# A change to a kernel

A Trainium2 kernel in raw Bass. Each change is traced through the code before it is run; then its result is given, and at the end why.

## The inputs

From the reference program:

~~~python
kernel_name = 'mk_vit_tower_d1_tok_img256_r4_a581df'
~~~

The reference program's inputs, by name, type and shape:

~~~text
x: float32 [16, 3, 224, 224]
L0_tok_W_embed: float32 [192, 64]
L0_tok_b_embed: float32 [64]
L0_tok_W_gcn: float32 [3, 64, 64]
L0_tok_b_gcn: float32 [3, 64]
L0_tok_W_out: float32 [64, 64]
L0_tok_b_out: float32 [64]
L0_tok_edge_index: int32 [2, 3024]
L0_attn_Win: float32 [64, 64]
L0_attn_bin_: float32 [64]
L0_attn_Wout: float32 [64, 64]
L0_attn_bout: float32 [64]
L0_attn_A: float32 [4, 64, 64]
L0_attn_Bm: float32 [4, 64, 64]
L0_attn_Cm: float32 [4, 64, 64]
L0_attn_Dm: float32 [4, 64, 64]
L0_ffn_attention_mask: float32 [8, 1, 1, 1024]
L0_ffn_wr: float32 [64, 1]
L0_ffn_br: float32 [1]
L0_ffn_w1: float32 [64, 256]
L0_ffn_b1: float32 [256]
L0_ffn_w2: float32 [256, 64]
L0_ffn_b2: float32 [64]
~~~

## The kernel

This version passes the check below. Parts that the changes do not touch are left out, as marked.

~~~python
from contextlib import ExitStack
import concourse.bass as bass
from concourse import mybir
F32 = mybir.dt.float32
BF16 = mybir.dt.bfloat16
I32 = mybir.dt.int32
ALU = mybir.AluOpType
ACT = mybir.ActivationFunctionType
AX = mybir.AxisListType
NB = 16
NP = NB // 2
HP = NP // 2
GRID = 28
N = GRID * GRID
TT = 112
NT = N // TT
HN = N // 2
CH = 64
LC = 28
NCH = N // LC
NG = 3
NL = 4
# ... lines 23 to 26 left out
QB = CH + 1
LEVELS = 5
KK = N // 2 - 1
UNITS = 2 * NT
# ... lines 31 to 40 stand in the diff
          c_ident, c_tri, c_sum, c_pos, c_digit, c_edges, c_band, c_deg, out):
    ctx = ExitStack()
    with ctx:
        def sb(name, shape, dt=F32):
            return ctx.enter_context(nc.sbuf_tensor(name, shape, dt))
        def sem(name):
            return ctx.enter_context(nc.semaphore(name))
        PS = ctx.enter_context(nc.psum_tensor("PS", [128, 8, 512], F32))
        TOK = NT * NB * CH
        UC = sb("UC", [128, NP, N])
        UCF = UC[:, :, :].rearrange("p g n -> p (g n)")
        BIG = sb("BIG", [128, 2 * TOK])
        T = BIG[0:TT, 0:TOK].rearrange("p (k b c) -> p k b c", k=NT, b=NB)
        RES = BIG[0:TT, TOK:].rearrange("p (k b c) -> p k b c", k=NT, b=NB)
        HW = BIG[0:TT, 0:TOK].rearrange("p (k g m) -> p k g m", k=NT, g=NP)
# ... lines 56 to 58 left out
        CM = sb("CM", [128, NT * N])
# ... lines 60 to 79 left out
        XTB = sb("XTB", [128, 2 * 3 * HN])
# ... lines 81 to 86 left out
        GEL = XTB[0:TT, 0:1024].rearrange("p (s c) -> p s c", s=2)
        R = sb("R", [128, NL, LC, QB])
        RF = R[:, :, :, :].rearrange("p l q c -> p (l q c)")
        W1 = RF[:, 0:512].rearrange("p (q m) -> p q m", q=4)
        W2 = RF[:, 512:1024].rearrange("p (q m) -> p q m", q=4)
        WR = RF[:, 1024:2048].rearrange("p (g d b) -> p g d b", g=NP, d=8)
# ... lines 93 to 101 left out
        SUMM = sb("SUMM", [128, 129])
# ... lines 103 to 107 left out
        WL = sb("WL", [128, 3, 128])
        BIAS = sb("BIAS", [128, 10])
        BROW = sb("BROW", [TT, 5, CH])
# ... lines 111 to 122 left out
        WROW = CM[:, 0:N]
# ... lines 124 to 127 left out
        CNT = sb("CNT", [128, 2])
        PREF = sb("PREF", [128, 2], I32)
        WTOK = sb("WTOK", [TT, NT, NB])
        GEB = sb("GEB", [TT, 2, NT, NB], BF16)
        GSUM = sb("GSUM", [TT, NB])
# ... lines 133 to 139 left out
        wr_set = sem("wr_set")
        zeroed = sem("zeroed")
# ... lines 142 to 172 left out
        tok_ev = sem("tok_ev")
        gel_used = sem("gel_used")
        t_ready = sem("t_ready")
        tp_mm = sem("tp_mm")
        uc_ready = sem("uc_ready")
        toep = sem("toep")
        taps_in = sem("taps_in")
# ... lines 180 to 187 left out
        mean_set = sem("mean_set")
        t_ready_p = sem("t_ready_p")
        res_b = sem("res_b")
        r_mm = sem("r_mm")
        cnt_rd = sem("cnt_rd")
        rad_mm = sem("rad_mm")
        msk_rd = sem("msk_rd")
        msk_mm = sem("msk_mm")
        f_mm = sem("f_mm")
# ... lines 197 to 202 stand in the diff
        prep, level_end = [], []
        def bank():
            return PS[:, 4 + len(prep) % 4, :]
        def product(mms, copies, after):
# ... lines 207 to 211 left out
        def layers(ap):
            return ap.rearrange("p (l c) -> p l c", l=NL)
        def blocks(dst, src):
            return [(dst(slice(64 * a, 64 * a + 64), a), src(slice(64 * a, 64 * a + 64))) for a in range(2)]
        def build_prep():
            b = bank()
            product([(b[0:64, l:l + 1], PAR[:, 2, l, 0:64], ONES[0:64, 128:129]) for l in range(NL)],
                    [(Q[l][:, 0, CH:QB], b[0:64, l:l + 1]) for l in range(NL)], -1)
            b = bank()
            product([(b[0:64, 64 * l:64 * l + 64], PAR[:, 0, l, 0:64], IDENT[0:64, 0:64]) for l in range(NL)],
# ... lines 222 to 280 left out
        def prep_level(i):
            lo = level_end[i - 1] if 0 < i <= len(level_end) else 0
# ... lines 283 to 287 left out
        halves = [slice(0, 64), slice(64, 128)]
# ... lines 289 to 294 left out
        par_loads += [(WIO[:, j, 64 * a:64 * a + 64], w) for j, w in enumerate((w_in, w_out)) for a in range(2)]
        wts_loads = [(POS[:, :], c_pos)]
        for s in halves:
            wts_loads += [
                (WE[s, :, s], w_embed.rearrange("(c q) m -> q c m", c=3)), (BIAS[s, 0:1], b_embed.unsqueeze(1)),
                (WG[s, :, s], w_gcn.rearrange("l c m -> c l m")), (BIAS[s, 1:4], b_gcn.rearrange("l c -> c l")),
                (WL[s, 0, s], w_tok), (BIAS[s, 4:8], b1.rearrange("(q c) -> c q", c=64)), (BIAS[s, 9:10], wr),
            ]
        late_loads = [
            (tri_f, c_tri), (SUMM[:, :], c_sum), (DIG[:, :], c_digit),
            (BROW[:, 0, :], b_tok.partition_broadcast(TT)), (BROW[:, 1, :], b_in.partition_broadcast(TT)),
            (BROW[:, 2, :], b_out.partition_broadcast(TT)), (BROW[:, 3, :], b2.partition_broadcast(TT)),
# ... lines 307 to 313 stand in the diff
                eng.wait_ge(t_ready_p, (2 * q + h) * (NT - DVE_N) + k - DVE_N + 1)
        ACT_E, DVE_E, POOL_E = [0, 2], [1], [3]
        def permuted(eng, e):
            n = e // 4
            if e % 4 in ACT_E:
                eng.wait_ge(perm_a, 2 * n + ACT_E.index(e % 4) + 1)
            elif e % 4 in DVE_E:
# ... lines 321 to 323 left out
        def permute(eng, copy, e, done):
# ... lines 325 to 329 left out
            copy(XP[:, e % 4, :, :].rearrange("p g (a j) -> p g a j", a=16),
                 src[:, GH * (e % 2):GH * (e % 2) + GH]).then_inc(done, 1)
        @block.sync
        def _(sp):
# ... lines 334 to 343 left out
            sp.wait_ge(zeroed, 1)
# ... lines 345 to 350 left out
            for l in range(NL):
                if l > 0:
                    sp.wait_ge(sconv_mm, 2 * l)
                else:
                    sp.wait_ge(zeroed, 3)
                    sp.wait_ge(pre_ev, NPREP)
                for a, s in enumerate(halves):
                    sp.dma_start(RW[s, :, 64 * a:64 * a + 64], R[s, l, :, 0:CH]).then_inc(taps_in, 16)
            sp.wait_ge(zeroed, 4)
# ... lines 360 to 362 left out
            for g in range(NP):
                sp.wait_ge(o_done, g + 1)
                for a in range(2):
                    sp.dma_start(out_v[:, :, 2 * g + a, :], T[:, :, 2 * g + a, :]).then_inc(stored, 16)
            sp.wait_ge(stored, 16 * NB)
        @block.tensor
        def _(pe):
            mm = nc.tensor.matmul
# ... lines 371 to 377 left out
            pe.wait_ge(zeroed, 2)
            pe.wait_ge(flag_mm, 1)
            mm(PS[0:1, 5, 0:1], ONES[0:EP, 0:1], NE_[:, 0:1], start=True, stop=True).then_inc(flag_mm, 1)
# ... lines 381 to 449 left out
            def hidden(l):
                for h in range(2):
                    if l > 0:
                        pe.wait_ge(h_ready, (l - 1) * NP + HP * (h + 1))
# ... lines 454 to 461 left out
            def aggregate(l, sparse):
                for g in range(NP):
                    n = l * NP + g
                    pe.wait_ge(hw_ev, l * UNITS + (g // HP + 1) * NT)
                    if n >= 2:
                        pe.wait_ge(agg_sc, n - 1)
                    for s in range(2):
                        started = False
                        for k in range(NT):
                            lo, hi = (max(TT * k - GRID, HN * s), min(TT * k + TT + GRID, HN * s + HN)) if sparse else \
# ... lines 472 to 474 left out
                            w = BAND[:, lo - TT * k + GRID:hi - TT * k + GRID] if sparse else ADJ[:, k, lo:hi]
                            last = mm(PS[:, 4 + 2 * (n % 2) + s, lo - HN * s:hi - HN * s], HW[:, k, g, :], w,
# ... lines 477 to 485 left out
            def tok_stage(s, w, h, ready):
                for k in range(NT):
                    n = s * UNITS + h * NT + k
                    ready(k)
                    if n >= 2:
                        pe.wait_ge(tok_ev, n - 1)
                    for g in range(HP):
                        last = mm(PS[0:TT, n % 2, 128 * g:128 * g + 128], UC[:, HP * h + g, TT * k:TT * k + TT],
                                  w, start=True, stop=True)
# ... lines 495 to 503 stand in the diff
                        pe.wait_ge(uc_ready, n - 1)
                    for g in range(HP):
                        last = nc.tensor.transpose(PS[:, 2 + n % 2, TT * g:TT * g + TT],
                                                   T[:, k, 8 * h + 2 * g:8 * h + 2 * g + 2, :], IDENT[0:TT, 0:TT])
# ... lines 508 to 523 stand in the diff
                    last = mm(PS[:, 6, 0:TT], RW[:, p, :], UCF[:, HP * N * h + LC - 1 - p:HP * N * (h + 1):LC],
                              start=(p == 0), stop=(p == LC - 1))
                    if p == LC - 1:
                        last.then_inc(sconv_mm, 1)
            def output_taps(s, p0, p1):
                l, h = s // 2, s % 2
                for p in range(p0, min(p1, LC)):
                    if p == 0:
                        pe.wait_ge(toep, l + 1)
                        if s > 1:
                            pe.wait_ge(zt_ev, s - 1)
                    last = mm(PS[0:64, 4 + h, 0:TT], RZ[:, p, 0:64], UCF[:, HP * N * h + LC - 1 - p:HP * N * (h + 1):LC],
# ... lines 536 to 538 left out
            def scan(s, r):
                sh = 1 << (r - 1)
                pe.wait_ge(scan_ev, (LEVELS + 1) * s + r)
                o = PS[:, 6 + r % 2, 0:TT].rearrange("p (g c) -> p g c", g=HP)
                mm(o, IDENT[:, :], SC[:, (r - 1) % 2, :, 1:LC + 1], start=True, stop=True)
                mm(o[:, :, sh:LC], SWS[:, s // 2, r - 1, :], SC[:, (r - 1) % 2, :, 1:LC + 1 - sh],
                   start=False, stop=True, skip_group_check=True).then_inc(scan_mm, 1)
            def z_states(s):
                pe.wait_ge(scan_ev, (LEVELS + 1) * (s + 1))
                mm(PS[0:64, 4 + s % 2, 0:TT], SWO[:, s // 2, :], SXF, start=False, stop=True,
                   skip_group_check=True).then_inc(z_mm, 1)
            def z_tokens(s):
                pe.wait_ge(z_ev, s + 1)
                zv = ZS[:, :, :].rearrange("p a (g k c) -> p c k g a", g=HP, c=4)
                for c in range(4):
                    last = mm(PS[0:TT, 4 + s % 2, 128:128 + 8 * NT], EJ[:, c, :], zv[:, c], start=(c == 0), stop=(c == 3))
                last.then_inc(zt_mm, 1)
            def advance(s):
                for r in range(1, LEVELS + 1):
# ... lines 558 to 568 stand in the diff
                pe.wait_ge(tok_ev, n - 1)
                for g in range(HP):
# ... lines 571 to 596 stand in the diff
                o = PS[0:TT, 7, 0:NT * NB].rearrange("p (k b) -> p k b", k=NT)
                mm(o, TRI[:, 0:TT], GEB[:, 1, :, :], start=True, stop=True)
                for k in range(NT - 1):
                    mm(o[:, k + 1:NT, :], TRI[:, TT:2 * TT],
                       GEB[:, 1, k:k + 1, :].broadcast_to([TT, NT - 1 - k, NB]), start=False, stop=True,
                       skip_group_check=True)
                mm(o, TRI[:, TT:2 * TT], GSB[:, :].unsqueeze(1).broadcast_to([TT, NT, NB]), start=False, stop=True,
                   skip_group_check=True).then_inc(msk_mm, 1)
            def up(g, q):
                for s in range(2):
                    n = 8 * g + 2 * q + s
# ... lines 608 to 614 stand in the diff
                n = 2 * g + s
# ... lines 616 to 656 stand in the diff
                if e + 2 < HALVES and (e + 2) % 4 in ACT_E:
                    permute(act, nc.scalar.copy, e + 2, perm_a)
                if e < 0:
# ... lines 660 to 662 left out
                for q in (0, 2):
                    act.wait_ge(emb_t, 3 * e + q + 1)
                    n = 5 if q < 2 else 4
                    nc.scalar.copy(XT[:, e % 2, :, 5 * q:5 * q + n, :],
                                   PS[:, q, 0:84 * n].rearrange("p (g c i) -> p c g i", g=n, c=3)).then_inc(emb_tv, 1)
            for l in range(NG):
                for g in range(NP):
                    n = l * NP + g
                    act.wait_ge(agg_sc, n + 1)
                    nc.scalar.activation(UC[:, g, :], AGG[:, n % 2, :], ACT.Relu,
# ... lines 673 to 686 stand in the diff
                else:
                    act.wait_ge(scan_mm, LEVELS * s + r)
                src = PS[:, 6 + r % 2, 0:TT].rearrange("p (g c) -> p g c", g=HP)
                if r < LEVELS:
                    nc.scalar.copy(SC[:, r % 2, :, 1:LC + 1], src).then_inc(scan_ev, 1)
                else:
                    nc.scalar.copy(SX[:, :, 1:LC], src[:, :, 0:LC - 1]).then_inc(scan_ev, 1)
            def z_out(s):
                act.wait_ge(z_mm, s + 1)
                for a in range(2):
                    rows = slice(32 * a, 32 * a + 32)
                    ins = nc.scalar.copy(ZS[rows, a, :], PS[rows, 4 + s % 2, 0:TT])
                ins.then_inc(z_ev, 1)
            def z_tokens(s):
                act.wait_ge(zt_mm, s + 1)
                if s > 1:
                    act.wait_ge(tok_ev, 2 * UNITS + (s - 1) * NT)
                nc.scalar.copy(ZT[:, s % 2, :, :].rearrange("p k b -> p (k b)"),
                               PS[0:TT, 4 + s % 2, 128:128 + 8 * NT]).then_inc(zt_ev, 1)
            def advance(s):
# ... lines 707 to 717 stand in the diff
                act.wait_ge(tok_mm, n + 1)
                if u >= 2:
                    act.wait_ge(gel_used, u - 1)
                for b in range(8):
                    ins = nc.scalar.activation(GEL[:, n % 2, CH * b:CH * b + CH], PS[0:TT, n % 2, CH * b:CH * b + CH],
                                               ACT.Gelu, bias=ZT[:, s % 2, k, b:b + 1])
# ... lines 724 to 737 stand in the diff
                for q in range(4):
                    for s in range(2):
                        n = 8 * g + 2 * q + s
# ... lines 741 to 750 stand in the diff
            def link(ins):
                chain[0] += 1
                ins.then_inc(pool_ch, 1)
                pool.wait_ge(pool_ch, chain[0])
            g_ = nc.gpsimd
            g_.memset(ONES[:, 0:128], 1.0)
            g_.memset(ONES[:, 128:129], 1.0 / CH)
            g_.memset(WE[:, :, :], 0.0)
            g_.memset(WG[:, :, :], 0.0)
            link(g_.memset(WL[:, :, :], 0.0))
            g_.memset(BIAS[:, :], 0.0).then_inc(zeroed, 1)
            pool.wait_ge(zeroed, 1)
# ... lines 763 to 765 left out
            g_.tensor_copy(II[:, 0:64], IDENT[0:64, 0:64])
            g_.tensor_copy(II[:, 64:128], IDENT[0:64, 0:64])
            for a in range(2):
                g_.tensor_scalar(CEN[:, 64 * a:64 * a + 64], IDENT[0:64, 0:64], -1.0 / CH, None, ALU.add)
# ... lines 770 to 782 left out
            g_.memset(TRI[:, TT:2 * TT], 1.0).then_inc(zeroed, 1)
            for e in range(HALVES):
                if e % 4 in POOL_E:
                    permute(pool, g_.tensor_copy, e, perm_p)
                if e == 3:
                    pool.wait_ge(perm_p, 1)
                    pool.wait_ge(late_in, 16 * len(late_loads))
                    link(g_.tensor_copy(TRI[:, 0:TT], tri_f))
# ... lines 791 to 794 left out
            with nc.gpsimd.If(other_graph > 0):
                g_.memset(EYEW[:, :], 0.0).then_inc(pool_gen, 1)
                pool.wait_ge(pool_gen, 1)
                g_.affine_select(out=EYEW[:, :], in_=EYEW[:, :], compare_op=ALU.not_equal, fill=1.0, base=N,
                                 pattern=[[-1, 2 * N]], channel_multiplier=1).then_inc(pool_gen, 1)
                pool.wait_ge(pool_gen, 2)
                g_.iota(IOTA[:, :], pattern=[[1, N]], base=0, channel_multiplier=0,
                        allow_small_or_imprecise_dtypes=True).then_inc(eye_set, 1)
                pool.wait_ge(eye_set, 1)
            pool.wait_ge(agg_mm, NG * NP)
            pool.wait_ge(h_ready, NG * NP)
            link(g_.memset(RZ[:, :, :], 0.0))
# ... lines 807 to 813 stand in the diff
                    link(g_.tensor_tensor(t, src[:, k, 8 * h:8 * h + 8, :], mean, ALU.subtract))
                    g_.tensor_tensor(t, t, rstd, ALU.mult).then_inc(t_ready_p, 1)
            for h in range(2):
                norm(0, h, RES)
                pool.wait_ge(t_ready, (h + 1) * DVE_N)
                rv = RES[:, :, 8 * h:8 * h + 8, :]
# ... lines 820 to 855 stand in the diff
            v_ = nc.vector
            def link(ins):
                chain[0] += 1
                ins.then_inc(dve_ch, 1)
                dve.wait_ge(dve_ch, chain[0])
            def rsqrt(v, y, t, link=link):
                link(v_.tensor_scalar(t.bitcast(I32), v.bitcast(I32), 1, None, ALU.logical_shift_right))
                link(v_.tensor_scalar(y.bitcast(I32), t.bitcast(I32), -1.0, float(0x5f3759df), ALU.mult, ALU.add))
                for _ in range(3):
                    link(v_.scalar_tensor_tensor(out=t, in0=y, scalar=-0.5, in1=y, op0=ALU.mult, op1=ALU.mult))
                    link(v_.tensor_tensor(t, t, v, ALU.mult))
                    link(v_.scalar_tensor_tensor(out=y, in0=t, scalar=1.5, in1=y, op0=ALU.add, op1=ALU.mult))
# ... lines 868 to 877 left out
            v_.tensor_reduce(NE_[:, 0:1], EC_GRID.bitcast(F32), AX.X, ALU.add).then_inc(flag_mm, 1)
# ... lines 879 to 888 left out
            def embedded(e):
                dve.wait_ge(emb_mm, e + 1)
                cols = slice(GH * (e % 2), GH * (e % 2) + GH)
                v_.scalar_tensor_tensor(out=UC[:, e // 2, :].rearrange("p (i g) -> p g i", i=GRID)[:, cols, :],
                                        in0=PS[:, 3, 0:HN].rearrange("p (g i) -> p g i", g=GH), scalar=BIAS[:, 0:1],
                                        in1=POS[:, :].rearrange("p (i g) -> p g i", i=GRID)[:, cols, :],
                                        op0=ALU.add, op1=ALU.add).then_inc(emb_ev, 1)
# ... lines 896 to 914 left out
            with nc.vector.If(other_graph > 0):
# ... lines 916 to 922 left out
                for s in range(2):
# ... lines 924 to 930 left out
                    for k in range(NT):
                        v_.tensor_copy(ADJ[:, k, HN * s:HN * s + HN], PS[0:TT, k, 0:HN]).then_inc(adj_ev, 1)
# ... lines 933 to 935 left out
            for l in range(NG):
                for h in range(2):
                    for k in range(NT):
                        n = l * UNITS + h * NT + k
                        dve.wait_ge(hw_mm, n + 1)
                        if h == 0 and k == 0 and l > 0:
                            dve.wait_ge(agg_mm, l * NP)
                        v_.tensor_scalar(HW[:, k, HP * h:HP * h + HP, :].rearrange("p g m -> p (g m)"), PS[0:TT, n % 2, :],
                                         DG[:, 1, k:k + 1], None, ALU.mult).then_inc(hw_ev, 1)
                for g in range(NP):
                    n = l * NP + g
# ... lines 947 to 950 left out
                    v_.tensor_tensor(AGG[:, n % 2, :].rearrange("p (s j) -> p s j", s=2), PS[:, b0:b0 + 2, 0:HN],
                                     DROW[:, :].rearrange("p (s j) -> p s j", s=2), ALU.mult).then_inc(agg_sc, 1)
            def norm(q, h, src, ready, twice=False):
# ... lines 954 to 960 stand in the diff
                me, mo = ST[:, h, :, 1], ST[:, h, :, 4]
                diff, var, tmp, eps_var = LNS[:, 0, :], LNS[:, 1, :], LNS[:, 2, :], LNS[:, 5, :]
                v_.tensor_tensor(diff, me, mo, ALU.subtract)
                v_.tensor_tensor(LNS[:, 3, :], me, mo, ALU.add)
                link(v_.tensor_tensor(tmp, ST[:, h, :, 2], ST[:, h, :, 5], ALU.add))
                v_.tensor_scalar(MEAN[:, h, :], LNS[:, 3, :], 0.5, None, ALU.mult)
                v_.tensor_tensor(LNS[:, 4, :], diff, diff, ALU.mult)
                link(v_.tensor_scalar(tmp, tmp, 1.0 / CH, None, ALU.mult))
                link(v_.scalar_tensor_tensor(out=var, in0=LNS[:, 4, :], scalar=0.25, in1=tmp, op0=ALU.mult, op1=ALU.add))
                link(v_.tensor_scalar(eps_var, var, EPS, None, ALU.add))
                rsqrt(eps_var, RSTD[:, h, :], tmp)
                if twice:
                    link(v_.tensor_tensor(tmp, RSTD[:, h, :], RSTD[:, h, :], ALU.mult))
                    link(v_.tensor_tensor(tmp, tmp, var, ALU.mult))
                    link(v_.tensor_scalar(eps_var, tmp, EPS, None, ALU.add))
                    rsqrt(eps_var, LNS[:, 3, :], tmp)
                    link(v_.tensor_tensor(RSTD[:, h, :], RSTD[:, h, :], LNS[:, 3, :], ALU.mult))
                v_.tensor_copy(LNS[:, 3, 0:1], LNS[:, 4, 0:1]).then_inc(mean_set, 1)
                mean, rstd = (v[:, h, 0:8 * DVE_N].rearrange("p (k b) -> p k b", b=8).unsqueeze(3)
                              .broadcast_to([TT, DVE_N, 8, CH]) for v in (MEAN, RSTD))
                t = T[:, 0:DVE_N, 8 * h:8 * h + 8, :]
                link(v_.tensor_tensor(t, src[:, 0:DVE_N, 8 * h:8 * h + 8, :], mean, ALU.subtract))
                for k in range(DVE_N):
                    v_.tensor_tensor(t[:, k], t[:, k], rstd[:, k], ALU.mult).then_inc(t_ready, 1)
            def row(j):
                return BROW[:, j, :].unsqueeze(1).broadcast_to([TT, 8, CH])
            def from_psum(s, h, dst, other):
                for k in range(NT):
                    n = s * UNITS + h * NT + k
                    dve.wait_ge(tok_mm, n + 1)
                    v_.tensor_tensor(dst[:, k, 8 * h:8 * h + 8, :], PS[0:TT, n % 2, :].rearrange("p (b c) -> p b c", b=8),
                                     other(k), ALU.add).then_inc(tok_ev, 1)
# ... lines 993 to 1002 stand in the diff
                    diag = bass.AP(tensor=flat.tensor, offset=flat.offset + LC + 32 * a,
                                   ap=[list(flat.ap[0]), [ZW - 1, LC], [1, LC]])
# ... lines 1005 to 1021 stand in the diff
                link(v_.tensor_tensor(KEY[:, 3:4], KEY[:, 2:3], key, ALU.bitwise_xor))
            def radix(r):
                sh = RADIX[r]
                tail = r == len(RADIX) - 1
                link(v_.tensor_tensor(KEY[:, 0:1], PREF[:, 0:1], DIG[:, r:r + 1], ALU.bitwise_or))
                threshold(KEY[:, 0:1])
                link(v_.tensor_scalar(JUNK, WROW, KEY[:, 3:4].bitcast(F32), 0.0, ALU.is_ge, ALU.add, accum_out=CNT[:, 0:1]))
                v_.tensor_scalar(CNT[:, 1:2], CNT[:, 0:1], SUMM[:, 128:129], 0.5 if tail else 1.0, ALU.is_ge,
# ... lines 1030 to 1036 stand in the diff
            def mask_rows():
                threshold(PREF[:, 0:1])
                thr = KEY[0:NB, 3:4].bitcast(F32)
                v_.tensor_scalar(GTR, WROW[0:NB, :], thr, None, ALU.is_gt)
# ... lines 1041 to 1049 stand in the diff
                o = PS[0:TT, 7, 0:NT * NB].rearrange("p (k b) -> p k b", k=NT)
# ... lines 1051 to 1093 stand in the diff
def _shape_constants():
    import numpy as np
    pos = np.arange(N, dtype=np.float32)[:, None]
    div = np.exp(np.arange(0, CH, 2, dtype=np.float32) * np.float32(-np.log(10000.0) / CH)).astype(np.float32)
    ang = (pos * div).astype(np.float32).astype(np.float64)
    pe = np.zeros((N, CH), np.float32)
# ... lines 1100 to 1102 left out
    same = np.equal(np.arange(128)[:, None] % NB, np.arange(128)[None, :] % NB).astype(np.float32)
    d = (np.arange(128) // NB).astype(np.int64)[:, None]
    digit = np.concatenate([(d << s if s else d & 3) for s in RADIX], 1)
    reach = np.where(d == 0, 0, KK).astype(np.float32)
    digit[:NB] = 0x00800000
    digit = (digit & 0xFFFFFFFF).astype(np.uint32).view(np.int32)
# ... lines 1109 to 1146 left out
~~~

## The check

Each version is built for the chip and then run in the instruction-level simulator with its race detector on. The run must end, and the outputs must be finite and agree with the reference within bounds. A version can fail by a data race, a semaphore race, a deadlock, NaN or inf, wrong values, a read of memory that it has not written, or a refusal by the build. The simulator fills memory that was never written with NaN and refuses most reads of bytes that still belong to an earlier tile.

## Change 1, to the kernel above

~~~diff
--- before.py
+++ after.py
@@ -31,10 +31,13 @@
 EPS = 1e-5
 RADIX = [29, 26, 23, 20, 17, 14, 11, 8, 5, 2, 0]
 BW = TT + 2 * GRID
-YB0 = 2
+YB0 = 4
 HALVES = 2 * NP
 GH = GRID // 2
+MASK_BANK = [2, 3, 6]
+FIRST = 3
 STEPS = 2 * NL
+ORDER = {(4, 1): (5, 0), (5, 0): (4, 1)}
 DVE_N = 5
 def tower(nc, x, w_embed, b_embed, w_gcn, b_gcn, w_tok, b_tok, edges, w_in, b_in, w_out, b_out,
           A, B, C, D, wr, br, w1, b1, w2, b2,
@@ -197,6 +200,9 @@
         f_ev = sem("f_ev")
         y_mm = sem("y_mm")
         y_ev = sem("y_ev")
+        y_b = sem("y_b")
+        w_mm = sem("w_mm")
+        w_ev = sem("w_ev")
         o_done = sem("o_done")
         stored = sem("stored")
         block = ctx.enter_context(nc.Block())
@@ -307,7 +313,13 @@
             (BROW[:, 4, :], b2.partition_broadcast(TT)),
             (BIAS[:, 8:9], br.partition_broadcast(128)),
         ]
+        def turned(r, h):
+            if r < 2:
+                return (2 * h + r) * NT
+            q, h = ORDER.get((r - 1, h), (r - 1, h))
+            return (q + 1) * UNITS + h * NT
         def normed(eng, q, h, k):
+            q, h = ORDER.get((q, h), (q, h))
             if k < DVE_N:
                 eng.wait_ge(t_ready, (2 * q + h) * DVE_N + k + 1)
             else:
@@ -495,9 +507,9 @@
                     last.then_inc(tok_mm, 1)
             def transposes(r, h, k0=0, k1=NT):
                 for k in range(k0, k1):
-                    n = r * UNITS + h * NT + k
+                    n = turned(r, h) + k
                     if r == 1:
-                        pe.wait_ge(tok_ev, n + 1)
+                        pe.wait_ge(tok_ev, UNITS + h * NT + k + 1)
                     else:
                         normed(pe, max(r - 1, 0), h, k)
                     if n >= 2:
@@ -508,16 +520,16 @@
                     last.then_inc(tp_mm, 1)
             for h in range(2):
                 tok_stage(0, WL[:, 0, :], h, lambda k: pe.wait_ge(h_ready, (NG - 1) * NP + HP * (h + 1)))
-            for h in range(2):
+            def mixer_input(h):
                 transposes(0, h)
-                tok_stage(1, WL[:, 1, :], h, lambda k: pe.wait_ge(uc_ready, h * NT + k + 1))
-            for h in range(2):
+                tok_stage(1, WL[:, 1, :], h, lambda k: pe.wait_ge(uc_ready, turned(0, h) + k + 1))
                 transposes(1, h)
+            mixer_input(0)
             def state_taps(s, p0, p1):
                 l, h = s // 2, s % 2
                 for p in range(p0, min(p1, LC)):
                     if p == 0:
-                        pe.wait_ge(uc_ready, (l + 1) * UNITS + (h + 1) * NT)
+                        pe.wait_ge(uc_ready, turned(l + 1, h) + NT)
                         pe.wait_ge(taps_in, 32 * (l + 1))
                         if s > 0:
                             pe.wait_ge(scan_ev, (LEVELS + 1) * s)
@@ -558,11 +570,7 @@
                     output_taps(s, 6 * r - 6, 6 * r)
                     scan(s, r)
                 z_states(s)
-                if s > 0:
-                    transposes((s - 1) // 2 + 2, (s - 1) % 2, 0, 2)
                 z_tokens(s)
-                if s > 0:
-                    transposes((s - 1) // 2 + 2, (s - 1) % 2, 2, NT)
             def direct(s, k):
                 l, h = s // 2, s % 2
                 n = 2 * UNITS + s * NT + k
@@ -571,26 +579,41 @@
                     last = mm(PS[0:TT, n % 2, 128 * g:128 * g + 128], UC[:, HP * h + g, TT * k:TT * k + TT],
                               SWD[:, l, :, :], start=True, stop=True)
                 last.then_inc(tok_mm, 1)
+            def project(h, k):
+                w = h * NT + k
+                pe.wait_ge(uc_ready, turned(5, h) + k + 1)
+                if w >= 2:
+                    pe.wait_ge(w_ev, w - 1)
+                for g in range(HP):
+                    last = mm(PS[0:TT, 6 + w % 2, 128 * g:128 * g + 128], UC[:, HP * h + g, TT * k:TT * k + TT],
+                              WL[:, 2, :], start=True, stop=True)
+                last.then_inc(w_mm, 1)
             state_taps(0, 0, LC)
             advance(0)
+            mixer_input(1)
             for s in range(STEPS):
+                last_step = s + 1 == STEPS
                 for k in range(NT):
                     direct(s, k)
-                    if s + 1 < STEPS:
-                        state_taps(s + 1, 4 * k, 4 * k + 4)
-                if s + 1 < STEPS:
+                    if s > 0 and k < 3:
+                        transposes((s - 1) // 2 + 2, (s - 1) % 2, (0, 2, 5)[k], (2, 5, NT)[k])
+                    if not last_step:
+                        lo, hi = (4 * k, 4 * k + 4) if s == 0 else (7 * (k - 3), 7 * (k - 2))
+                        state_taps(s + 1, max(lo, 0), max(hi, 0))
+                    elif k >= 3:
+                        project(0, 2 * (k - 3))
+                        if 2 * (k - 3) + 1 < NT:
+                            project(0, 2 * (k - 3) + 1)
+                if not last_step:
                     advance(s + 1)
-            tok_stage(6, WL[:, 2, :], 0, lambda k: pe.wait_ge(uc_ready, 5 * UNITS + k + 1))
-            transposes(5, 1)
-            tok_stage(6, WL[:, 2, :], 1, lambda k: pe.wait_ge(uc_ready, 5 * UNITS + NT + k + 1))
             def radix(r):
                 pe.wait_ge(cnt_rd, r + 1)
-                mm(PS[:, 6, 0:1], SUMM[:, 0:128], CNT[:, 1:2], start=True, stop=True).then_inc(rad_mm, 1)
+                mm(PS[:, 7, 0:1], SUMM[:, 0:128], CNT[:, 1:2], start=True, stop=True).then_inc(rad_mm, 1)
             def masks():
                 pe.wait_ge(msk_rd, 1)
                 for v, row in enumerate((WROW[0:NB, :], GTR, EQR)):
                     for k in range(NT):
-                        last = nc.tensor.transpose(PS[0:TT, 4 + v, NB * k:NB * k + NB], row[:, TT * k:TT * k + TT],
+                        last = nc.tensor.transpose(PS[0:TT, MASK_BANK[v], NB * k:NB * k + NB], row[:, TT * k:TT * k + TT],
                                                    IDENT[0:NB, 0:NB])
                 last.then_inc(msk_mm, 1)
                 pe.wait_ge(msk_rd, 2)
@@ -608,7 +631,7 @@
                     if n >= 2:
                         pe.wait_ge(f_ev, n - 1)
                     else:
-                        pe.wait_ge(tok_ev, 7 * UNITS)
+                        pe.wait_ge(tok_ev, 6 * UNITS)
                     mm(PS[:, n % 2, 0:HN], W1[:, q, :], UC[:, g, HN * s:HN * s + HN],
                        start=True, stop=True).then_inc(f_mm, 1)
             def down(g, s):
@@ -616,41 +639,44 @@
                 pe.wait_ge(f_ev, 8 * g + 8)
                 if n >= 2:
                     pe.wait_ge(y_ev, n - 1)
-                if n < 2:
-                    pe.wait_ge(uc_ready, 7 * UNITS - NT)
                 for k in range(4 * s, min(4 * s + 4, NT)):
                     for q in range(4):
                         last = mm(PS[0:TT, YB0 + s, 128 * (k - 4 * s):128 * (k - 4 * s) + 128],
                                   HID[:, g % 2, q, TT * k:TT * k + TT], W2[:, q, :], start=(q == 0), stop=(q == 3))
                 last.then_inc(y_mm, 1)
+            def pair(g, part):
+                if part < 2:
+                    up(g, 2 * part)
+                    up(g, 2 * part + 1)
+                else:
+                    down(g, part - 2)
             transposes(6, 0)
             pe.wait_ge(mlp_in, 16 * 4)
-            pe.wait_ge(uc_ready, 6 * UNITS + NT)
-            for q in range(4):
-                up(0, q)
+            pe.wait_ge(uc_ready, turned(6, 0) + NT)
+            for g in range(FIRST):
+                for part in range(4):
+                    pair(g, part)
+                if g == 0:
+                    transposes(5, 1)
+                    for k in range(NT):
+                        project(1, k)
             transposes(6, 1)
             pe.wait_ge(uc_ready, 7 * UNITS)
             pe.wait_ge(wr_set, 1)
             for s in range(2):
                 for g in range(NP):
-                    last = mm(PS[:, 4 + s, 0:HN], WR[:, g, :, :].rearrange("p d b -> p (d b)"), UC[:, g, HN * s:HN * s + HN],
+                    last = mm(PS[:, 6 + s, 0:HN], WR[:, g, :, :].rearrange("p d b -> p (d b)"), UC[:, g, HN * s:HN * s + HN],
                               start=(g == 0), stop=(g == NP - 1))
             last.then_inc(r_mm, 1)
             r = 0
-            for g in range(NP):
+            for g in range(FIRST, NP):
                 for part in range(4):
-                    if part < 2:
-                        if g > 0:
-                            up(g, 2 * part)
-                            up(g, 2 * part + 1)
-                    else:
-                        down(g, part - 2)
+                    pair(g, part)
                     if r < len(RADIX):
                         radix(r)
-                        r += 1
                     elif r == len(RADIX):
                         masks()
-                        r += 1
+                    r += 1
         @block.scalar
         def _(act):
             for e in range(-2, HALVES):
@@ -673,14 +699,13 @@
                                          bias=BIAS[:, 1 + l:2 + l]).then_inc(h_ready, 1)
             def to_uc(r, h, k0=0, k1=NT):
                 for k in range(k0, k1):
-                    n = r * UNITS + h * NT + k
+                    n = turned(r, h) + k
                     act.wait_ge(tp_mm, n + 1)
                     nc.scalar.copy(UC[:, HP * h:HP * h + HP, TT * k:TT * k + TT],
                                    PS[:, 2 + n % 2, 0:HP * TT].rearrange("p (g t) -> p g t", g=HP))\
                         .then_inc(uc_ready, 1)
-            for r in range(2):
-                for h in range(2):
-                    to_uc(r, h)
+            to_uc(0, 0)
+            to_uc(1, 0)
             def scan(s, r):
                 if r == 0:
                     act.wait_ge(sconv_mm, s + 1)
@@ -707,11 +732,7 @@
                 for r in range(LEVELS + 1):
                     scan(s, r)
                 z_out(s)
-                if s > 0:
-                    to_uc((s - 1) // 2 + 2, (s - 1) % 2, 0, 2)
                 z_tokens(s)
-                if s > 0:
-                    to_uc((s - 1) // 2 + 2, (s - 1) % 2, 2, NT)
             def gelu(s, k):
                 n = 2 * UNITS + s * NT + k
                 u = s * NT + k
@@ -724,14 +745,16 @@
                 ins.then_inc(tok_ev, 1)
             act.wait_ge(zeroed, 2)
             advance(0)
+            to_uc(0, 1)
+            to_uc(1, 1)
             for s in range(STEPS):
                 act.wait_ge(zt_ev, s + 1)
                 for k in range(NT):
                     gelu(s, k)
+                    if s > 0 and k < 3:
+                        to_uc((s - 1) // 2 + 2, (s - 1) % 2, (0, 2, 5)[k], (2, 5, NT)[k])
                 if s + 1 < STEPS:
                     advance(s + 1)
-            to_uc(5, 1)
-            to_uc(6, 0)
             def mlp_gelu(g):
                 if g >= 2:
                     act.wait_ge(y_mm, 2 * g - 2)
@@ -741,10 +764,22 @@
                         act.wait_ge(f_mm, n + 1)
                         nc.scalar.activation(HID[:, g % 2, q, HN * s:HN * s + HN], PS[:, n % 2, 0:HN],
                                              ACT.Gelu_apprx_tanh, bias=BIAS[:, 4 + q:5 + q]).then_inc(f_ev, 1)
-            mlp_gelu(0)
-            to_uc(6, 1)
-            for g in range(1, NP):
+            def y_out(g, s):
+                nk, k0 = (4 if s == 0 else 3), 4 * s
+                act.wait_ge(y_mm, 2 * g + s + 1)
+                if s == 0:
+                    act.wait_ge(res_b, 3 + g // HP)
+                nc.scalar.copy(T[:, k0:k0 + nk, 2 * g:2 * g + 2, :].rearrange("p k a c -> p k (a c)"),
+                               PS[0:TT, YB0 + s, 0:128 * nk].rearrange("p (k m) -> p k m", k=nk)).then_inc(y_ev, 1)
+            to_uc(6, 0)
+            for g in range(NP):
+                if g == FIRST:
+                    to_uc(6, 1)
                 mlp_gelu(g)
+                y_out(g, 0)
+                y_out(g, 1)
+                if g == 0:
+                    to_uc(5, 1)
         @block.gpsimd
         def _(pool):
             chain = [0]
@@ -807,7 +842,8 @@
             g_.memset(RW[:, :, :], 0.0).then_inc(zeroed, 1)
             pool.wait_ge(zeroed, 3)
             def norm(q, h, src):
-                pool.wait_ge(mean_set, 2 * q + h + 1)
+                place = ORDER.get((q, h), (q, h))
+                pool.wait_ge(mean_set, 2 * place[0] + place[1] + 1)
                 for k in range(DVE_N, NT):
                     t = T[:, k, 8 * h:8 * h + 8, :]
                     mean, rstd = (v[:, h, 8 * k:8 * k + 8].unsqueeze(2).broadcast_to([TT, 8, CH]) for v in (MEAN, RSTD))
@@ -820,36 +856,49 @@
                 for k in range(NT):
                     ins = g_.tensor_tensor(rv[:, k], rv[:, k], BROW[:, 2, :].unsqueeze(1).broadcast_to([TT, 8, CH]), ALU.add)
                 ins.then_inc(res_b, 1)
-            for l in range(NL):
-                for h in range(2):
-                    for k in range(NT):
-                        u = l * UNITS + h * NT + k
-                        pool.wait_ge(tok_ev, 2 * UNITS + u + 1)
-                        tv = T[:, k, 8 * h:8 * h + 8, :]
-                        g_.tensor_tensor(tv, tv, GEL[:, u % 2, :].rearrange("p (b c) -> p b c", b=8),
-                                         ALU.add).then_inc(gel_used, 1)
-                    norm(1 + l, h, T)
-                if l + 1 == NL:
-                    pool.wait_ge(taps_in, 32 * NL)
-                    pool.wait_ge(toep, NL)
-                    link(g_.memset(RF[:, 0:2048], 0.0))
-                    for a, s in enumerate(halves):
-                        flat = RF[s, 1024:2048]
-                        diag = bass.AP(tensor=flat.tensor, offset=flat.offset + a,
-                                       ap=[list(flat.ap[0]), [8 * NB + 2, NP], [NB, 8]])
-                        link(g_.tensor_copy(diag, BIAS[s, 9:10].unsqueeze(2).broadcast_to([64, NP, 8])))
-                    g_.memset(GSUM[:, :], 0.0).then_inc(zeroed, 1)
-                    pool.wait_ge(zeroed, 4)
-                    g_.memset(GSUM[:, :], 0.0).then_inc(wr_set, 1)
-                    pool.wait_ge(wr_set, 1)
-            for h in range(2):
+            def mlp_room():
+                pool.wait_ge(taps_in, 32 * NL)
+                pool.wait_ge(toep, NL)
+                link(g_.memset(RF[:, 0:1024], 0.0))
+                g_.memset(RF[:, 1024:2048], 0.0).then_inc(zeroed, 1)
+                pool.wait_ge(zeroed, 4)
+                for a, s in enumerate(halves):
+                    flat = RF[s, 1024:2048]
+                    diag = bass.AP(tensor=flat.tensor, offset=flat.offset + a,
+                                   ap=[list(flat.ap[0]), [8 * NB + 2, NP], [NB, 8]])
+                    link(g_.tensor_copy(diag, BIAS[s, 9:10].unsqueeze(2).broadcast_to([64, NP, 8])))
+                g_.memset(GSUM[:, :], 0.0).then_inc(wr_set, 1)
+                pool.wait_ge(wr_set, 1)
+            def last_norm(h):
                 norm(5, h, RES)
-                pool.wait_ge(t_ready, (10 + h + 1) * DVE_N)
-                pool.wait_ge(t_ready_p, (10 + h + 1) * (NT - DVE_N))
+                for k in (DVE_N - 1, NT - 1):
+                    normed(pool, 5, h, k)
                 for k in range(NT):
                     rv = RES[:, k, 8 * h:8 * h + 8, :]
                     ins = g_.tensor_tensor(rv, rv, T[:, k, 8 * h:8 * h + 8, :], ALU.add)
                 ins.then_inc(res_b, 1)
+            def b2_added(g):
+                pool.wait_ge(y_ev, 2 * g + 2)
+                t = T[:, :, 2 * g:2 * g + 2, :].rearrange("p k a c -> p k (a c)")
+                row = BROW[:, 3:5, :].rearrange("p a c -> p (a c)").unsqueeze(1).broadcast_to([TT, NT, 2 * CH])
+                g_.tensor_tensor(t, t, row, ALU.add).then_inc(y_b, 1)
+            for s in range(STEPS):
+                l, h = s // 2, s % 2
+                if s == STEPS - 2:
+                    mlp_room()
+                for k in range(NT):
+                    u = s * NT + k
+                    pool.wait_ge(tok_ev, 2 * UNITS + u + 1)
+                    tv = T[:, k, 8 * h:8 * h + 8, :]
+                    g_.tensor_tensor(tv, tv, GEL[:, u % 2, :].rearrange("p (b c) -> p b c", b=8),
+                                     ALU.add).then_inc(gel_used, 1)
+                if s == STEPS - 1:
+                    last_norm(0)
+                norm(1 + l, h, T)
+            b2_added(0)
+            last_norm(1)
+            for g in range(1, NP):
+                b2_added(g)
         @block.vector
         def _(dve):
             chain = [0]
@@ -954,7 +1003,7 @@
                 for k in range(NT):
                     ready(k)
                     if k == 0 and q > 0:
-                        dve.wait_ge(t_ready_p, (2 * q + h - 1) * (NT - DVE_N))
+                        normed(dve, q - 1, h, NT - 1)
                     for b in range(8):
                         ins = v_.bn_stats(ST[:, h, 8 * k + b, :], src[:, k, 8 * h + b, :])
                 link(ins)
@@ -993,10 +1042,6 @@
             dve.wait_ge(late_in, 16 * len(late_loads))
             from_psum(0, 0, RES, lambda k: row(0))
             from_psum(0, 1, RES, lambda k: row(0))
-            norm(0, 0, RES, lambda k: dve.wait_ge(tok_ev, k + 1))
-            from_psum(1, 0, T, lambda k: row(1))
-            norm(0, 1, RES, lambda k: dve.wait_ge(tok_ev, NT + k + 1))
-            from_psum(1, 1, T, lambda k: row(1))
             def toeplitz(l):
                 for a, s in enumerate(halves):
                     flat = RZ[s, :, :].rearrange("p q z -> p (q z)")
@@ -1005,17 +1050,28 @@
                     link(v_.tensor_copy(diag, R[s, l, :, CH].unsqueeze(1).broadcast_to([64, LC, LC])))
                 v_.memset(RZ[halves[1], :, 60:64], 0.0)
                 v_.memset(RZ[halves[0], :, LC:60], 0.0).then_inc(toep, 1)
+            norm(0, 0, RES, lambda k: dve.wait_ge(tok_ev, k + 1))
+            from_psum(1, 0, T, lambda k: row(1))
             dve.wait_ge(zeroed, 3)
             toeplitz(0)
+            norm(0, 1, RES, lambda k: dve.wait_ge(tok_ev, NT + k + 1))
+            from_psum(1, 1, T, lambda k: row(1))
+            def last_norm(h):
+                dve.wait_ge(res_b, h + 1)
+                for k in range(NT):
+                    w = h * NT + k
+                    dve.wait_ge(w_mm, w + 1)
+                    rv = RES[:, k, 8 * h:8 * h + 8, :]
+                    v_.tensor_tensor(rv, PS[0:TT, 6 + w % 2, :].rearrange("p (b c) -> p b c", b=8), rv, ALU.add).then_inc(w_ev, 1)
+                norm(5, h, RES, lambda k: dve.wait_ge(w_ev, h * NT + k + 1))
             for s in range(STEPS):
+                if s == STEPS - 1:
+                    last_norm(0)
                 if s % 2 and s + 1 < STEPS:
                     dve.wait_ge(zconv_mm, s + 1)
                     toeplitz(s // 2 + 1)
                 norm(1 + s // 2, s % 2, T, lambda k: dve.wait_ge(gel_used, s * NT + k + 1), s // 2 + 1 == NL)
-            for h in range(2):
-                dve.wait_ge(res_b, h + 1)
-                from_psum(6, h, RES, lambda k: RES[:, k, 8 * h:8 * h + 8, :])
-                norm(5, h, RES, lambda k: dve.wait_ge(tok_ev, 6 * UNITS + h * NT + k + 1))
+            last_norm(1)
             def threshold(key):
                 link(v_.tensor_scalar(KEY[:, 1:2], key, 31, -1, ALU.arith_shift_right, ALU.bitwise_xor))
                 link(v_.tensor_scalar(KEY[:, 2:3], KEY[:, 1:2], -2147483648, None, ALU.bitwise_or))
@@ -1030,7 +1086,7 @@
                                  ALU.mult).then_inc(cnt_rd, 1)
             def digit(r):
                 dve.wait_ge(rad_mm, r + 1)
-                link(v_.tensor_scalar(PREF[:, 1:2], PS[:, 6, 0:1], -1.0, None, ALU.add))
+                link(v_.tensor_scalar(PREF[:, 1:2], PS[:, 7, 0:1], -1.0, None, ALU.add))
                 if RADIX[r]:
                     link(v_.tensor_scalar(PREF[:, 1:2], PREF[:, 1:2], RADIX[r], None, ALU.logical_shift_left))
                 link(v_.tensor_tensor(PREF[:, 0:1], PREF[:, 0:1], PREF[:, 1:2], ALU.bitwise_or))
@@ -1041,9 +1097,9 @@
                 v_.tensor_scalar(EQR, WROW[0:NB, :], thr, None, ALU.is_equal).then_inc(msk_rd, 1)
             def masks():
                 dve.wait_ge(msk_mm, 1)
-                v_.tensor_copy(WTOK[:, :, :].rearrange("p k b -> p (k b)"), PS[0:TT, 4, 0:TT])
-                v_.tensor_copy(GEB[:, 0, :, :].rearrange("p k b -> p (k b)"), PS[0:TT, 5, 0:TT])
-                link(v_.tensor_copy(GEB[:, 1, :, :].rearrange("p k b -> p (k b)"), PS[0:TT, 6, 0:TT]))
+                v_.tensor_copy(WTOK[:, :, :].rearrange("p k b -> p (k b)"), PS[0:TT, MASK_BANK[0], 0:TT])
+                v_.tensor_copy(GEB[:, 0, :, :].rearrange("p k b -> p (k b)"), PS[0:TT, MASK_BANK[1], 0:TT])
+                link(v_.tensor_copy(GEB[:, 1, :, :].rearrange("p k b -> p (k b)"), PS[0:TT, MASK_BANK[2], 0:TT]))
                 link(v_.tensor_reduce(GSUM[:, :], GEB[:, 0, :, :].rearrange("p k b -> p b k"), AX.X, ALU.add))
                 v_.tensor_copy(GSB[:, :], GSUM[:, :]).then_inc(msk_rd, 1)
                 dve.wait_ge(msk_mm, 2)
@@ -1051,43 +1107,21 @@
                 link(v_.scalar_tensor_tensor(out=few, in0=o, scalar=float(KK), in1=GEB[:, 1, :, :], op0=ALU.is_lt, op1=ALU.mult))
                 link(v_.tensor_tensor(few, few, GEB[:, 0, :, :], ALU.add))
                 link(v_.tensor_tensor(WM[:, :, :], few, WTOK[:, :, :], ALU.mult))
-            def b2_row(nk):
-                return BROW[:, 3:5, :].rearrange("p a c -> p (a c)").unsqueeze(1).broadcast_to([TT, nk, 2 * CH])
-            def y_out(g, s):
-                nk, k0 = (4 if s == 0 else 3), 4 * s
-                dve.wait_ge(y_mm, 2 * g + s + 1)
-                if s == 0:
-                    dve.wait_ge(res_b, 3 + g // HP)
-                v_.tensor_tensor(T[:, k0:k0 + nk, 2 * g:2 * g + 2, :].rearrange("p k a c -> p k (a c)"),
-                                 PS[0:TT, YB0 + s, 0:128 * nk].rearrange("p (k m) -> p k m", k=nk), b2_row(nk), ALU.add)\
-                    .then_inc(y_ev, 1)
             def finish(g):
-                dve.wait_ge(y_ev, 2 * g + 2)
+                dve.wait_ge(y_b, g + 1)
                 t = T[:, :, 2 * g:2 * g + 2, :]
                 link(v_.tensor_tensor(t, t, WM[:, :, 2 * g:2 * g + 2].unsqueeze(3).broadcast_to([TT, NT, 2, CH]), ALU.mult))
                 v_.tensor_tensor(t, t, RES[:, :, 2 * g:2 * g + 2, :], ALU.add).then_inc(o_done, 1)
             dve.wait_ge(r_mm, 1)
-            link(v_.tensor_scalar(WROW.rearrange("p (s j) -> p s j", s=2), PS[:, 4:6, 0:HN], BIAS[:, 8:9], None, ALU.add))
+            link(v_.tensor_scalar(WROW.rearrange("p (s j) -> p s j", s=2), PS[:, 6:8, 0:HN], BIAS[:, 8:9], None, ALU.add))
             link(v_.memset(PREF[:, :], 0))
-            r = 0
-            masked = 0
+            for r in range(len(RADIX)):
+                radix(r)
+                digit(r)
+            mask_rows()
+            masks()
             for g in range(NP):
-                for part in range(4):
-                    if r < len(RADIX):
-                        radix(r)
-                    elif r == len(RADIX):
-                        mask_rows()
-                    if part >= 2:
-                        y_out(g, part - 2)
-                    if r < len(RADIX):
-                        digit(r)
-                    elif r == len(RADIX):
-                        masks()
-                    r += 1
-                if r > len(RADIX):
-                    while masked <= g:
-                        finish(masked)
-                        masked += 1
+                finish(g)
 _INS = ["x", "L0_tok_W_embed", "L0_tok_b_embed", "L0_tok_W_gcn", "L0_tok_b_gcn", "L0_tok_W_out", "L0_tok_b_out",
         "L0_tok_edge_index", "L0_attn_Win", "L0_attn_bin_", "L0_attn_Wout", "L0_attn_bout", "L0_attn_A", "L0_attn_Bm",
         "L0_attn_Cm", "L0_attn_Dm", "L0_ffn_wr", "L0_ffn_br", "L0_ffn_w1", "L0_ffn_b1", "L0_ffn_w2", "L0_ffn_b2"]
~~~

### Trace

1. The hunks in order.
- Constants: `YB0` 2→4, `MASK_BANK`, `FIRST`, `ORDER`; semaphores `y_b`, `w_mm`, `w_ev`.
- `turned`, `normed`: numbering of `uc_ready`/`tp_mm` and `t_ready`/`t_ready_p`.
- PE: `mixer_input`, `state_taps` wait, `advance` without transposes, `project` (banks 6/7), the step loop, radix bank 7, mask banks 2, 3, 6, `up`, `down` (banks 4/5), the MLP order, router banks 6/7.
- Act: `to_uc` order; `y_out` moved here, writing T.
- Pool: `mlp_room`, `last_norm`, `b2_added`.
- DVE: norm wait, order of `toeplitz(0)`, `last_norm`, router read of banks 6:8, `finish` on `y_b`.

2. Numbering, with NT=7 and UNITS=14. `turned` gives (0,0)=0, (1,0)=7, (0,1)=14, (1,1)=21, (2,0)=28, (2,1)=35, (3,·)=42/49, (4,·)=56/63, (5,0)=70, (6,0)=77, (5,1)=84, (6,1)=91. PE issues (0,0),(1,0), then (0,1),(1,1), then in step s the pair `((s-1)//2+2, (s-1)%2)` from 28 at s=1 to 70 at s=7, then (6,0),(5,1),(6,1). Act runs `to_uc` in the same order, (5,1) after g=0 and (6,1) at g=3. The numbers run contiguously to 98 = 7*UNITS, so the bank alternation `2 + n % 2` and wait `n-1` hold.

3. Norm order on DVE: (0,0),(0,1),(1,0)...(4,0) at slots 0..8, then `last_norm(0)` = (5,0) at slot 9, (4,1) at slot 10, (5,1) at slot 11. `ORDER` swaps exactly (4,1) and (5,0). Pool uses `mean_set` 10 for (5,0), 11 for (4,1), 12 for (5,1), and runs them in that order. Could DVE overwrite MEAN/RSTD while Pool reads them? norm(5,0) waits `t_ready_p` 18, norm(4,1) waits 16, norm(5,1) waits 22; each is Pool's completion of the previous norm of the same half.

4. `tok_ev` has two incrementers, DVE up to 28 and Act after. Can a gelu increment stand in for DVE's 28th? `transposes(1,1)` waits `UNITS + 7 + 6 + 1` = 28 on PE before `direct(0,0)`, and the gelu waits `tok_mm` 29. Act's increments therefore follow all of DVE's.

5. Start of the mixer. PE: `mixer_input(0)`, `state_taps(0)` (waits `uc_ready` 14), `advance(0)`, `mixer_input(1)`. `output_taps` needs `toep` 1; DVE reaches `toeplitz(0)` after `from_psum(1,0)` and only needs `zeroed` 3, which Pool raises before its first norm. Act does `to_uc(0,0)`, `to_uc(1,0)`, `advance(0)`, then half 1. No cycle forms. UC half 1 is still read by `tok_stage(0,..,1)`, which precedes `transposes(0,1)`; the Trainium skill's TensorE page says matmuls complete in program order.

6. Step loop. Step 0: taps 4k..4k+4, k=6 gives 24..28, wait `uc_ready` 28. Step 1: k=0..2 give clamped empty ranges, k=3 gives 0..7, k=6 gives 21..28; the wait at p=0 is turned(2,0)+7=35, filled by the transposes after k=0,1,2. Step 6: `state_taps(7)` waits 70, and (4,1) ends at 70. Does the PE/Act interleave stall? `transposes` 2..5 index 4 needs Act's index 2, which Act reaches after gelu(s,1), whose `direct(s,1)` is already issued. Closed. UC half (s-1)%2 is overwritten only after direct(s-1) and output_taps(s-1), both earlier on PE.

7. Step 7. `project(0,·)` runs w=0,1 at k=3, 2,3 at k=4, 4,5 at k=5 and 6 at k=6; the guard excludes 7. `uc_ready` 71..77 comes from `to_uc(5,0)`, in pieces after gelu(7,0), gelu(7,1) and gelu(7,2). Banks 6/7 were last read by the scan; `z_states(7)` waited `scan_ev` 48. DVE's `last_norm(0)` waits `w_mm` 1..7. Pool's seven GEL additions do not wait on it, so gelus proceed. Does norm(5,0) overwrite T half 0 while `transposes(5,0)` reads it? All `w_ev` 7 follow project(0,6), which follows `uc_ready` 77. Closed.

8. `mlp_room` moved to the start of step 6. It waits `taps_in` 128 (the last DMA needs `sconv_mm` 6, from step 4) and `toep` 4 (DVE in step 5). The region 0:2048 of R lies in layers 0 and 1. Both memsets complete before `zeroed` 4 and the chain; the diagonals start after Pool's own wait; the PE router waits `wr_set`. Weight DMAs wait `zeroed` 4. The lines naming those DMAs' targets and HID's bytes are left out.

9. MLP. `up` n=0,1 waits `tok_ev` 84 = 28+56, all gelus, so banks 0/1 and the tap banks 4/5 are drained (Act read `z_tokens(7)` before those gelus). `down` uses banks 4/5, n≥2 waits `y_ev` n-1. Removing the `uc_ready` wait from `down` is consistent with leaving banks 2/3. Act order mlp_gelu(0), y_out(0,0), y_out(0,1), to_uc(5,1) matches PE's down(0), transposes(5,1). HID slot reuse at g=2 waits `y_mm` 2.

10. T writes by Act. `y_out(0,0)` waits `res_b` 3, from Pool's `last_norm(0)` after `t_ready` 50 and `t_ready_p` 20 and its addition into RES; g=4 waits 4. PE's transposes(6,h) precede the relevant `y_mm`. Pool's b2 addition waits `y_ev` 2g+2, DVE's `finish` waits `y_b` g+1. BROW rows 3 and 4 both hold b2, so the 128-wide row is right. Pool touches SBUF only, legal under the Trainium skill's PSUM page.

11. A possible cycle: Pool's `b2_added(0)` stands before `last_norm(1)`. It needs y_out(0,1), which needs `res_b` 3 and down(0,1); neither depends on last_norm(1). PE's project(1) waits DVE's `w_ev`, and DVE arrives after norm(4,1), for which Pool's share precedes `b2_added(0)`. Closed.

12. Tail banks. Router sums write 6/7 after transposes(6,1), which needed norm(5,1), hence `w_ev` 14. Radix in bank 7 waits `cnt_rd`, after DVE copied 6:8. Masks in 2/3 follow `uc_ready` 98; bank 6 was read for WROW; TRI sums in bank 7 follow `msk_rd` 2. `up`/`down` stay in 0, 1, 4, 5, so no bank collision. PE has 20 parts for 11 radix rounds and one mask call.

13. Weighing: no cycle, unordered access or count mismatch follows from the printed lines. The riskiest new access is the early norm(5,0) write into T half 0, closed by `dve.wait_ge(w_mm, w + 1)` behind `uc_ready` 77. The residual doubt is HID's and the DMA targets' hidden bytes. A pass is forecast.

Verdict before the run: it passes the check (chance of passing: 87 in 100).

### Result

The version passed the check.

## Why change 1 passed

A near version deadlocked:

~~~text
DeadlockException: Deadlock detected!
simulate(): machine quiescent with 37 timeline(s) still parked — deadlock:
  core 0 I-130: parked on SemWait { wait: SyncWait { sync_type: semaphore, id: 169, ant_name: Some("o_done"), wait_mode: sem_ge_imm, wait_value: Some(1), wait_reg: None }, receive_overhead_ns: 0 }
  core 0 I-3342: parked on SemWait { wait: SyncWait { sync_type: semaphore, id: 143, ant_name: Some("uc_ready"), wait_mode: sem_ge_imm, wait_value: Some(83), wait_reg: None }, receive_overhead_ns: 29 }
[cut]
~~~

From that version to this one:

~~~diff
--- before.py
+++ after.py
@@ -315,5 +315,8 @@
         ]
         def turned(r, h):
-            return (2 * h + r) * NT if r < 2 else r * UNITS + h * NT
+            if r < 2:
+                return (2 * h + r) * NT
+            q, h = ORDER.get((r - 1, h), (r - 1, h))
+            return (q + 1) * UNITS + h * NT
         def normed(eng, q, h, k):
             q, h = ORDER.get((q, h), (q, h))
~~~

PE issues the late transposes as (5,0), (6,0), (5,1), (6,1), and Act copies in that order. Each waits on running totals, so `turned` must number them by issue order. The line that does this is `q, h = ORDER.get((r - 1, h), (r - 1, h))`: (5,0) starts at 70, (6,0) at 77, (5,1) at 84, (6,1) at 91.

The near version returned `r * UNITS + h * NT`, which gives (6,0) 84 and (5,1) 77. After (5,0), `uc_ready` and `tp_mm` both stand at 77. `transposes(6, 0)` then starts with n = 84 and needs `uc_ready` at n-1 = 83, which is exactly the wait in the message on I-3342. Only Act raises `uc_ready`; its `to_uc(6, 0)` would wait `tp_mm` 85, which PE cannot reach. That Act is parked there is likely, as the message is cut. The `o_done` wait at 1 on I-130 is the output stage downstream.

With the right base, (6,0) asks only for `uc_ready` 76 and Act for `tp_mm` 78, both reachable. The rule comes from the code: a cumulative wait may ask only for increments issued without depending on it. The message confirms it.

The trace in hindsight. The forecast was right. Step 2 decided it: it listed (5,0)=70, (6,0)=77, (5,1)=84, (6,1)=91 and matched them to the PE and Act issue order, which is the property the near version lacked. The recount of `t_ready` 50, `t_ready_p` 20, 18, 16 and 22, `mean_set` 10, 11 and 12, `tok_ev` 84 and `scan_ev` 48 agrees with the code. Step 13 named the write into T half 0 as the riskiest access; the near run points to the numbering instead. Step 8 left open the bytes of HID and the targets of the weight DMAs, on left-out lines; the pass settles them for the simulator, while the chip is not run.

To carry over. When a change reorders work whose semaphore waits use computed running totals, list the numbering function's value for each piece in issue order on producer and consumer, and check that the values run on without a gap.
